# A change to a kernel

A Trainium2 kernel in raw Bass for eight cores. Each change is traced through the code before it is run; then its result is given, and at the end why.

## The inputs

The reference program's inputs, by name, type and shape, before any split over the cores:

~~~text
L0_attn_x: float32 [16, 2048, 1024]
L0_attn_W_r: float32 [1024, 1024]
L0_attn_W_k: float32 [1024, 1024]
L0_attn_W_v: float32 [1024, 1024]
L0_attn_W_w: float32 [1024, 1024]
L0_attn_W_o: float32 [1024, 1024]
L0_attn_u: float32 [16, 64]
L0_attn_tm_r: float32 [1024]
L0_attn_tm_k: float32 [1024]
L0_attn_tm_v: float32 [1024]
L0_attn_tm_w: float32 [1024]
L0_attn_ln_w: float32 [64]
L0_attn_ln_b: float32 [64]
L0_ffn_w_gate: float32 [4096, 1024]
L0_ffn_w_up: float32 [4096, 1024]
L0_ffn_w_down: float32 [1024, 4096]
~~~

## The kernel

This version passes the check below. Parts that the changes do not touch are left out, as marked.

~~~python
import contextlib
import numpy as np
import ml_dtypes
import concourse.bass as bass
import concourse.mybir as mybir
from concourse.bass_utils import run_bass_kernel_spmd
F32 = mybir.dt.float32
F16 = mybir.dt.float16
BF16 = mybir.dt.bfloat16
F8 = mybir.dt.float8e4
AF = mybir.ActivationFunctionType
ALU = mybir.AluOpType
AX = mybir.AxisListType
BQ, T, D, H, DH = 2, 2048, 1024, 16, 64
FF = 4096
NT = 16
SEQ = 8
NG = 32
EPS = 1e-5
RND = 1536.0
C4 = float(np.exp(1e-4))
MIXI = {"w": 0, "r": 1, "k": 2, "v": 3}
NCHUNK = 96
NSTG = 4
NNEG = 2
SUM_TILES = [14, 14, 14, 14, 14, 14, 12]
QNT_TILES = [12, 12, 12, 12, 12, 12, 12, 12]
Q0 = len(SUM_TILES)
LAG = 2
def build():
    nc = bass.Bass("TRN2", target_bir_lowering=False, dynamic_dma_scratch_size=2048)
    ext = lambda n, s, d=F32: nc.dram_tensor(n, s, d, kind="ExternalInput").ap()
    scr = lambda n, s, d: nc.dram_tensor(n, s, d, kind="Internal").ap()
    x_h = ext("x", [BQ * T, D])
    wf_h = {k: ext("w%st" % k, [D, D]) for k in "wrkvo"}
    wg_h, wu_h, wd_h = ext("wgt", [D, FF]), ext("wut", [D, FF]), ext("wdt", [FF, D])
    cf_h = ext("cf", [128, 306])
    cb_h = ext("cb", [128, 322], BF16)
    out_h = nc.dram_tensor("out", [BQ * T, D], F32, kind="ExternalOutput").ap()
    g8_h, u8_h, d8_h = scr("g8", [D, FF], F8), scr("u8", [D, FF], F8), scr("d8", [FF, D], F8)
    x1_h = scr("x1", [BQ * T, D], F32)
    es = contextlib.ExitStack()
    with es:
        def alloc(stack, name, shape, d):
            return stack.enter_context(nc.sbuf_tensor(name, shape, d))
        S = lambda name: es.enter_context(nc.semaphore(name))
        cf = alloc(es, "cf_s", [128, 306], F32)
        cb = alloc(es, "cb_s", [128, 322], BF16)
        wsc = alloc(es, "wsc", [128, 16], F32)
        acc = alloc(es, "acc", [128, NCHUNK], F32)
        ones, cmat, tm, up = cf[:, 0:128], cf[:, 128:258], cf[:, 258:290], cf[:, 290:298]
        lnw, lnb, eps_c, c4_c = [cf[:, 298 + i:299 + i] for i in range(4)]
        one_c = cf[:, 0:1]
        ident, bones = cb[:, 0:128], cb[:, 128:256]
        mstr, hsel = cb[:, 256:320], cb[:, 320:322]
        with contextlib.ExitStack() as ea:
            A = lambda n, s, d: alloc(ea, n, s, d)
            W = {k: A("W" + k, [128, 8, 1024], BF16) for k in "wrkvo"}
            xT = A("xT", [128, 8, 272], BF16)
            dx = A("dx", [128, 8, 256], BF16)
            mixb = [A("mix%d" % i, [128, 8, 256], BF16) for i in range(3)]
            lp = A("lp", [128, 2, 1024], F32)
            e1 = [A("e1_%d" % i, [128, 512], F32) for i in range(2)]
            e2 = [A("e2_%d" % i, [128, 8, 65], F32) for i in range(2)]
            ekb = [A("ek%d" % i, [128, 512], F32) for i in range(2)]
            xin = [A("xin%d" % i, [128, 1024], F32) for i in range(2)]
            xln = [A("xln%d" % i, [128, 1024], BF16) for i in range(2)]
            stg = [A("stg%d" % i, [128, 1024], F32) for i in range(NSTG)]
            neg = [A("neg%d" % i, [128, 1024], BF16) for i in range(NNEG)]
            q8 = [A("q8_%d" % i, [128, 1024], F8) for i in range(2)]
            rr = [A("rr%d" % i, [128, 8, 256], F32) for i in range(2)]
            rt = A("rt", [128, 8, 256], BF16)
            kt = A("kt", [128, 8, 256], BF16)
            re = [A("re%d" % i, [128, 2, 256], BF16) for i in range(2)]
            vv = A("vv", [128, 2, 1024], BF16)
            vb = A("vb", [128, 2, 1024], BF16)
            ktT = A("ktT", [128, 8, 2, 128], BF16)
            sf = [A("sf%d" % i, [128, 1024], BF16) for i in range(2)]
            st = [A("st%d" % i, [128, 512], BF16) for i in range(2)]
            st32 = A("st32", [128, 512], F32)
            osq = [A("osq%d" % i, [128, 512], BF16) for i in range(2)]
            rstd = A("rstd", [128, 512], F32)
            tt = A("tt", [128, 512], F32)
            on = A("on", [128, 8, 256], BF16)
            xr = [A("xres%d" % i, [128, 1024], F32) for i in range(2)]
            bS = A("bS", [128, 32], F32)
            hinv = A("hinv", [128, 32], F32)
            ftr = A("ftr", [128, 8, 4], F32)
            bst = A("bst", [128, 2, 12], F32)
            mv = A("mv", [128, 2, 2], F32)
            rsd = A("rsd", [128, 2], F32)
            nb = A("nb", [128, 2], F32)
            vsum = A("vsum", [128, 2, 16], F32)
        with contextlib.ExitStack() as eb:
            B = lambda n, s, d: alloc(eb, n, s, d)
            wg = B("wg_s", [128, 8, FF], F8)
            wu = B("wu_s", [128, 8, FF], F8)
            wd = B("wd_s", [128, 32, D], F8)
            x1 = [B("x1_%d" % i, [128, 1024], F32) for i in range(4)]
            hh = B("hh", [128, 1024], F32)
            hq = B("hq", [128, 1024], F16)
            hqb = B("hqb", [128, 1024], BF16)
            hqT = [B("hqT%d" % i, [128, 8, 128], BF16) for i in range(2)]
# ... lines 104 to 113 left out
            gu = [B("gu%d" % i, [128, FF], F32) for i in range(2)]
            gq = B("gq", [128, FF], F16)
            gqb = B("gqb", [128, FF], BF16)
            gqT = B("gqT", [128, 32, 128], BF16)
            sil = [B("sil%d" % i, [128, 512], F32) for i in range(2)]
        ps = es.enter_context(nc.psum_tensor("ps", [128, 4096], F32))
        def bank(b, k=1):
            return ps[:, b * 512:(b + k) * 512]
        q_c = [S("q_const%d" % i) for i in range(2)]
        q_W = {k: S("q_W" + k) for k in "wrko"}
        q_stg = [S("q_stg%d" % i) for i in range(NSTG)]
        q_xin = [S("q_xin%d" % i) for i in range(2)]
        q_T = [S("q_T%d" % i) for i in range(2)]
        q_ktT = [S("q_ktT%d" % i) for i in range(2)]
        q_xres = [S("q_xres%d" % i) for i in range(2)]
        q_x1st = [S("q_x1st%d" % i) for i in range(2)]
        q_q8 = [S("q_q8%d" % i) for i in range(2)]
        q_w8 = [S("q_w8%s" % i) for i in "gud"]
        q_x1 = [S("q_x1_%d" % i) for i in range(4)]
        q_out = [S("q_out%d" % i) for i in range(4)]
        s_lnr, s_xln, s_w, s_l, s_re, s_rr, s_E, s_ek, s_v, s_sq, s_rstd, s_abs = [
            S("s_" + k) for k in ("lnr", "xln", "w", "l", "re", "rr", "E", "ek", "v", "sq",
                                  "rstd", "abs")]
        v_lnst, v_nb, v_col, v_mix, v_kt, v_ak, v_b, v_st, v_mask, v_t1, v_on, v_x1 = [
            S("v_" + k) for k in ("lnst", "nb", "col", "mix", "kt", "ak", "b", "st", "mask",
                                  "t1", "on", "x1")]
        v_wv, v_abs, v_acc, v_thr, v_q8 = [S("v_" + k) for k in ("wv", "abs", "acc", "thr", "q8")]
        v_vb, g_neg = S("v_vb"), S("g_neg")
        p_w, p_r, p_args, p_k, p_b, p_v, p_o, p_sc, p_kv, p_far, p_av, p_var, p_wsum = [
            S("p_" + k) for k in ("w", "r", "args", "k", "b", "v", "o", "sc", "kv", "far",
                                  "av", "var", "wsum")]
        p_of = {"w": p_w, "r": p_r, "k": p_k, "v": p_v}
        (s_ln2, s_h, s_sil) = [S("s_" + k) for k in ("ln2", "h", "sil")]
        v_st2, v_nb2, v_gu, v_out = [S("v_" + k) for k in ("st2", "nb2", "gu", "out")]
        p_gate, p_up, p_dn = [S("p_" + k) for k in ("gate", "up", "dn")]
        v_gqb, v_hqb = S("v_gqb"), S("v_hqb")
        q_gT, q_hT = S("q_gT"), S("q_hT")
        def block(h, i):
            return h[(i // 4) * 128:(i // 4 + 1) * 128, (i % 4) * 1024:(i % 4 + 1) * 1024]
        def chunk_src(i):
            j, r = i // 32, i % 32
            return rows(wd_h, r) if j == 2 else block((wg_h, wu_h)[j], r)
        def chunk_dst(i):
            j, r = i // 32, i % 32
            return rows(d8_h, r) if j == 2 else block((g8_h, u8_h)[j], r)
        def rows(h, g):
            return h[g * 128:(g + 1) * 128, :]
        def mixbuf(kind, m):
            return mixb[(4 * m + MIXI[kind]) % 3]
        def wide(w):
            return w.rearrange("(k p) o -> p k o", p=128)
        def sum_range(n):
            a = sum(SUM_TILES[:max(n, 0)])
            return range(a, a + (SUM_TILES[n] if 0 <= n < Q0 else 0))
        def qnt_count(n):
            return QNT_TILES[n - Q0] if Q0 <= n < Q0 + len(QNT_TILES) else 0
        blk = es.enter_context(nc.Block())
        @blk.sync
        def _(sy):
            for i, (dst, src) in enumerate(((cf, cf_h), (cb, cb_h))):
                sy.dma_start(out=dst[:], in_=src).then_inc(q_c[i], 16)
            def load_x(m):
                for g in range(2):
                    if m >= 1:
                        sy.wait_ge(s_xln, 2 * (m - 1) + g + 1)
                    sy.dma_start(out=xin[g][:], in_=rows(x_h, 2 * m + g)).then_inc(q_xin[g], 16)
            def turn_x(m):
                sy.wait_ge(v_col, m + 1)
                for g in range(2):
                    sy.wait_ge(s_xln, 2 * m + g + 1)
                    sy.dma_start_transpose(out=xT[:, :, 16 + 128 * g:144 + 128 * g],
                                           in_=xln[g][:]).then_inc(q_T[g], 16)
            def turn_kt(m):
                for h in range(2):
                    sy.wait_ge(v_kt, 4 * m + 2 * h + 2)
                    if m >= 1:
                        sy.wait_ge(p_kv, 4 * m)
                    sy.dma_start_transpose(
                        out=ktT[:, 4 * h:4 * h + 4, :, :].rearrange("p a b c -> p (a b) c"),
                        in_=kt[:, 4 * h:4 * h + 4, :].rearrange("p a b -> p (a b)")
                        ).then_inc(q_ktT[h], 16)
            def load_xres(n):
                for g in range(2):
                    if n >= 1:
                        sy.wait_ge(q_x1st[g], 16 * n)
                    sy.dma_start(out=xr[g][:], in_=rows(x_h, 2 * n + g)).then_inc(q_xres[g], 16)
            def store_x1(n):
                for g in range(2):
                    sy.wait_ge(v_x1, 4 * n + 2 * g + 2)
                    sy.dma_start(out=rows(x1_h, 2 * n + g), in_=xr[g][:]).then_inc(q_x1st[g], 16)
# ... lines 204 to 218 left out
            for i in range(2):
                sy.wait_ge(q_x1st[i], 16 * NT)
                sy.wait_ge(q_q8[i], 16 * (NCHUNK // 2))
            sy.wait_ge(v_on, 4 * NT)
            sy.wait_ge(p_o, 4 * NT)
# ... lines 224 to 227 left out
            def tr_h(g):
                sy.wait_ge(v_hqb, g + 1)
                if g >= 2:
                    sy.wait_ge(p_up, 8 * (g - 1))
                sy.dma_start_transpose(out=hqT[g % 2][:], in_=hqb[:]).then_inc(q_hT, 16)
            def tr_g(g):
                sy.wait_ge(v_gqb, g + 1)
                if g >= 1:
                    sy.wait_ge(p_dn, g)
                sy.dma_start_transpose(out=gqT[:], in_=gqb[:]).then_inc(q_gT, 16)
# ... lines 238 to 254 left out
            sy.wait_ge(v_out, NG)
            sy.dma_start(out=rows(out_h, NG - 1), in_=x1[(NG - 1) % 4][:]
                         ).then_inc(q_out[(NG - 1) % 4], 16)
            for i in range(4):
                sy.wait_ge(q_out[i], 16 * (NG // 4))
        @blk.gpsimd
        def _(gp):
            def stage(j, src):
                gp.dma_start(out=stg[j % NSTG][:], in_=src).then_inc(q_stg[j % NSTG], 16)
            def staged(j):
                gp.wait_ge(q_stg[j % NSTG], 16 * (j // NSTG + 1))
            def sum_free(i):
                if i < 0:
                    gp.wait_ge(v_wv, 8 + i + 1)
                elif i % 2:
                    gp.wait_ge(v_abs, i // 2 + 1)
                else:
                    gp.wait_ge(s_abs, i // 2 + 1)
            def cut(i):
                staged(8 + NCHUNK + i)
                if i >= NNEG:
                    gp.wait_ge(v_q8, i - NNEG + 1)
                gp.tensor_scalar(neg[i % NNEG][:], stg[i % NSTG][:],
                                 wsc[:, 3 + i // 32:4 + i // 32], None, ALU.is_lt
                                 ).then_inc(g_neg, 1)
            def put(i):
                gp.wait_ge(v_q8, i + 1)
                gp.dma_start(out=chunk_dst(i), in_=q8[i % 2][:]).then_inc(q_q8[i % 2], 16)
                if i + NSTG < NCHUNK:
                    stage(8 + NCHUNK + i + NSTG, chunk_src(i + NSTG))
            gp.dma_start(out=W["w"][:], in_=wide(wf_h["w"])).then_inc(q_W["w"], 16)
            gp.dma_start(out=W["r"][:], in_=wide(wf_h["r"])).then_inc(q_W["r"], 16)
            for c in range(NSTG):
                stage(c, rows(wf_h["v"], c))
            gp.dma_start(out=W["k"][:], in_=wide(wf_h["k"])).then_inc(q_W["k"], 16)
            for c in range(NSTG, 8):
                gp.wait_ge(v_wv, c - NSTG + 1)
                stage(c, rows(wf_h["v"], c))
            gp.dma_start(out=W["o"][:], in_=wide(wf_h["o"])).then_inc(q_W["o"], 16)
            for n in range(NT):
                for i in sum_range(n):
                    sum_free(i - NSTG)
                    stage(8 + i, chunk_src(i))
                if n == Q0:
                    for i in range(NSTG):
                        sum_free(NCHUNK - NSTG + i)
                        stage(8 + NCHUNK + i, chunk_src(i))
                    gp.wait_ge(v_thr, 1)
                a = sum(QNT_TILES[:max(n - Q0, 0)])
                for i in range(a, a + qnt_count(n)):
                    cut(i)
                    if i >= LAG:
                        put(i - LAG)
                if n + 1 == Q0 + len(QNT_TILES):
                    for i in range(NCHUNK - LAG, NCHUNK):
                        put(i)
        @blk.scalar
        def _(sc):
            sums = [0]
            def sum_chunk(n):
                i = sums[0]
                if i in sum_range(n):
                    sc.wait_ge(q_stg[i % NSTG], 16 * ((8 + i) // NSTG + 1))
                    sc.activation(stg[i % NSTG][:], stg[i % NSTG][:], AF.Abs,
                                  accum_out=acc[:, i:i + 1]).then_inc(s_abs, 1)
                    sums[0] += 2
            def ln_rstd(m):
                sc.wait_ge(v_lnst, m + 1)
                sc.activation(rsd[:], mv[:, :, 1], AF.Ln, bias=eps_c)
                sc.drain()
                sc.activation(rsd[:], rsd[:], AF.Exp, scale=-0.5).then_inc(s_lnr, 1)
            def ln_apply(m):
                sc.wait_ge(v_nb, m + 1)
                for g in range(2):
                    if m >= 1:
                        sc.wait_ge(q_T[g], 16 * m)
                    sc.activation(xln[g][:], xin[g][:], AF.Identity, bias=nb[:, g:g + 1],
                                  scale=rsd[:, g:g + 1]).then_inc(s_xln, 1)
            def w_evac(m, u):
                g, hf = u // 2, u % 2
                sc.wait_ge(p_w, 4 * m + u + 1)
                if u == 0 and m >= 1:
                    sc.wait_ge(p_args, 8 * m)
                sc.activation(lp[:, g, hf * 512:(hf + 1) * 512], bank(u % 2), AF.Exp, scale=-1.0
                              ).then_inc(s_w, 1)
                if hf:
                    sc.drain()
                    sc.activation(lp[:, g, :], lp[:, g, :], AF.Ln, bias=c4_c, scale=C4
                                  ).then_inc(s_l, 1)
            def r_evac(m, u):
                sc.wait_ge(p_r, 4 * m + u + 1)
                if u == 0 and m >= 2:
                    sc.wait_ge(v_on, 4 * (m - 1))
                sc.activation(rr[m % 2][:, 2 * u:2 * u + 2, :].rearrange("p a b -> p (a b)"),
                              bank(u % 2), AF.Exp, scale=-1.0).then_inc(s_re, 1)
            def r_fin(m, h):
                r = rr[m % 2][:, 4 * h:4 * h + 4, :].rearrange("p a b -> p (a b)")
                sc.drain()
                sc.activation(r, r, AF.Ln, bias=one_c)
                sc.drain()
                sc.activation(r, r, AF.Exp, scale=-1.0).then_inc(s_rr, 1)
            def decay(m, rc):
                p = rc // 2
                sc.wait_ge(p_args, 8 * m + rc + 1)
                if rc % 2 == 0 and 4 * m + p >= 2:
                    sc.wait_ge(v_ak, 4 * m + p - 1)
                a = bank(2 + rc % 2)[:, 0:260].rearrange("p (c t) -> p c t", t=65)
                h = rc % 2
                sc.activation(e1[p % 2][:, h * 256:(h + 1) * 256].rearrange("p (c t) -> p c t", t=64),
                              a[:, :, 0:64], AF.Exp)
                sc.activation(e2[p % 2][:, 4 * h:4 * h + 4, :], a, AF.Exp, scale=-1.0
                              ).then_inc(s_E, 1)
            def ek(m, p):
                sc.wait_ge(p_k, 4 * m + p + 1)
                for h in range(2):
                    sc.activation(ekb[p % 2][:, h * 256:(h + 1) * 256],
                                  bank(4 + p % 2)[:, h * 256:(h + 1) * 256], AF.Exp,
                                  bias=up[:, 2 * p + h:2 * p + h + 1]).then_inc(s_ek, 1)
            def v_evac(m, u):
                g, hf = u // 2, u % 2
                sc.wait_ge(p_v, 4 * m + u + 1)
                if u == 0 and m >= 1:
                    sc.wait_ge(p_av, 4 * m)
                    sc.wait_ge(v_vb, 2 * m)
                sc.activation(vv[:, g, hf * 512:(hf + 1) * 512], bank(u % 2), AF.Copy
                              ).then_inc(s_v, 1)
            def square(n, c):
                sc.wait_ge(p_av, 4 * n + c + 1)
                if 4 * n + c >= 2:
                    sc.wait_ge(p_var, 4 * n + c - 1)
                sc.activation(osq[c % 2][:], bank(6 + c % 2), AF.Square).then_inc(s_sq, 1)
            def rs(n, c):
                k = 4 * n + c
                sc.wait_ge(p_var, k + 1)
                if k >= 1:
                    sc.wait_ge(v_t1, k)
                sc.activation(rstd[:], bank(5), AF.Ln, bias=eps_c, scale=1.0 / DH)
                sc.drain()
                sc.activation(rstd[:], rstd[:], AF.Exp, scale=-0.5).then_inc(s_rstd, 1)
            def unit(m, i):
                if m < NT:
                    if i < 4:
                        w_evac(m, i)
                    else:
                        r_evac(m, i - 4)
                    if i == 5:
                        r_fin(m, 0)
            def part_a(n):
                for c in range(4):
                    unit(n + 1, 2 * c)
                    if c >= 1:
                        rs(n, c - 1)
                    square(n, c)
                    unit(n + 1, 2 * c + 1)
                    if c < 3:
                        sum_chunk(n)
                rs(n, 3)
            def part_b(n):
                m = n + 1
                if m < NT:
                    for p in range(4):
                        decay(m, 2 * p)
                        decay(m, 2 * p + 1)
                        if p == 0:
                            r_fin(m, 1)
                        ek(m, p)
                        sum_chunk(n)
                    for u in range(4):
                        v_evac(m, u)
                    if m + 2 < NT:
                        ln_rstd(m + 2)
                        ln_apply(m + 2)
            for i in range(2):
                sc.wait_ge(q_c[i], 16)
            ln_rstd(0)
            ln_apply(0)
            for i in range(8):
                unit(0, i)
            ln_rstd(1)
            ln_apply(1)
            part_b(-1)
            for n in range(NT):
                part_a(n)
                part_b(n)
            def ln2(g):
                sc.wait_ge(v_st2, g + 1)
                sc.activation(rs2[:, 0:1], mv2[:, 1:2], AF.Ln, bias=eps_c)
                sc.drain()
                sc.activation(rs2[:, 1:2], rs2[:, 0:1], AF.Exp, scale=-0.5).then_inc(s_ln2, 1)
            def h_apply(g):
                sc.wait_ge(v_nb2, g + 1)
                sc.activation(hh[:], x1[g % 4][:], AF.Identity, bias=nb2[:, 0:1],
                              scale=rs2[:, 1:2]).then_inc(s_h, 1)
            def silu(g, fc):
                k = 8 * g + fc
                sc.wait_ge(p_gate, k + 1)
                if k >= 2:
                    sc.wait_ge(v_gu, k - 1)
                sc.activation(sil[fc % 2][:], bank(fc % 2), AF.Silu,
                              scale=dqg[:, g % 2:g % 2 + 1]).then_inc(s_sil, 1)
            for g in range(2):
                ln2(g)
# ... lines 457 to 459 left out
            for g in range(NG):
                for fc in range(8):
                    if g + 1 < NG:
                        silu(g + 1, fc)
                    if fc == 2 and g + 2 < NG:
                        ln2(g + 2)
                    if fc == 4 and g + 2 < NG:
                        h_apply(g + 2)
        @blk.vector
        def _(v):
            qn = [0, 0]
            sums = [1]
            def sum_chunk(n):
                i = sums[0]
                if i in sum_range(n):
                    v.wait_ge(q_stg[i % NSTG], 16 * ((8 + i) // NSTG + 1))
                    v.tensor_reduce(acc[:, i:i + 1], stg[i % NSTG][:], axis=AX.X, op=ALU.add,
                                    apply_absolute_value=True).then_inc(v_abs, 1)
                    sums[0] += 2
            def q_chunk(n, last=False):
                if not last:
                    sum_chunk(n)
                    if qn[1] >= qnt_count(n):
                        return
                    qn[1] += 1
                    if n == Q0 and qn[1] <= LAG:
                        return
                i = qn[0]
                v.wait_ge(g_neg, i + 1)
                if i >= 2:
                    v.wait_ge(q_q8[i % 2], 16 * (i // 2))
                v.scalar_tensor_tensor(q8[i % 2][:], stg[i % NSTG][:], wsc[:, i // 32:i // 32 + 1],
                                       neg[i % NNEG][:], ALU.is_gt, ALU.subtract, saturate=False
                                       ).then_inc(v_q8, 1)
                qn[0] += 1
            def center_v():
                for c in range(8):
                    v.wait_ge(q_stg[c % NSTG], 16 * (c // NSTG + 1))
                    w3 = stg[c % NSTG][:].rearrange("p (h j) -> p h j", j=64)
                    v.reduce_sum(vsum[:, c % 2, :], w3, axis=AX.X)
                    v.drain()
                    v.scalar_tensor_tensor(W["v"][:, c, :].rearrange("p (h j) -> p h j", j=64),
                                           vsum[:, c % 2, :].unsqueeze(2).broadcast_to((128, 16, 64)),
                                           -1.0 / 64, w3, ALU.mult, ALU.add).then_inc(v_wv, 1)
            def w_total():
                v.wait_ge(s_abs, NCHUNK // 2)
                v.drain()
                v.reduce_sum(wsc[:, 12:15], acc[:].rearrange("p (j c) -> p j c", j=3), axis=AX.X
                             ).then_inc(v_acc, 1)
            def w_scales():
                v.wait_ge(p_wsum, 1)
                v.tensor_scalar(wsc[:, 9:12], ps[:, 7 * 512:7 * 512 + 3], 1.0 / (FF * D), 1e-5,
                                ALU.mult, ALU.max)
                v.drain()
                v.tensor_scalar(wsc[:, 0:3], wsc[:, 9:12], 0.5, None, ALU.mult)
                v.tensor_scalar(wsc[:, 3:6], wsc[:, 9:12], -0.5, None, ALU.mult)
                v.tensor_scalar(wsc[:, 6:9], wsc[:, 9:12], 1.0 / 127.0, None, ALU.mult)
                v.drain()
                v.engine_nop().then_inc(v_thr, 1)
            def ln_stats(m):
                for g in range(2):
                    v.wait_ge(q_xin[g], 16 * (m + 1))
                    for hf in range(2):
                        v.bn_stats(bst[:, g, 6 * hf:6 * hf + 6], xin[g][:, 512 * hf:512 * (hf + 1)])
                v.drain()
                v.bn_aggr(mv[:, 0, :], bst[:, 0, :])
                v.bn_aggr(mv[:, 1, :], bst[:, 1, :])
                v.drain()
                v.engine_nop().then_inc(v_lnst, 1)
            def ln_nb(m):
                v.wait_ge(s_lnr, m + 1)
                if m >= 1:
                    v.wait_ge(s_xln, 2 * m)
                v.scalar_tensor_tensor(nb[:], mv[:, :, 0], -1.0, rsd[:], ALU.mult, ALU.mult
                                       ).then_inc(v_nb, 1)
            def column(m):
                if m % SEQ == 0:
                    v.memset(xT[:, :, 15:16], 0.0).then_inc(v_col, 1)
                else:
                    v.tensor_copy(xT[:, :, 15:16], xT[:, :, 271:272]).then_inc(v_col, 1)
            def delta(m):
                for g in range(2):
                    v.wait_ge(q_T[g], 16 * (m + 1))
                v.tensor_sub(dx[:], xT[:, :, 16:272], xT[:, :, 15:271])
                v.drain()
            def mix(kind, m, a, b):
                i = MIXI[kind]
                if 4 * m + i >= 3 and a == 0:
                    pk, pn = "wrkv"[(4 * m + i - 3) % 4], (4 * m + i - 3) // 4
                    v.wait_ge(p_of[pk], 4 * (pn + 1))
                dst = mixbuf(kind, m)
                for dc in range(a, b):
                    v.scalar_tensor_tensor(dst[:, dc, :], dx[:, dc, :],
                                           tm[:, i * 8 + dc:i * 8 + dc + 1],
                                           xT[:, dc, 15:271], ALU.mult, ALU.add
                                           ).then_inc(v_mix, 1)
# ... lines 556 to 576 left out
            def factors():
                h3 = hinv[:].rearrange("p (a b) -> p a b", b=4)
                v.drain()
                v.tensor_mul(ftr[:, :, 1:4], h3[:, :, 0:3], h3[:, :, 1:4])
                v.tensor_copy(ftr[:, :, 0:1], h3[:, :, 0:1])
                v.drain()
            def b_copy(m):
                v.wait_ge(p_b, 4 * m + 4)
                if m >= 1:
                    v.wait_ge(v_vb, 2 * m)
                v.tensor_copy(bS[:], bank(6)[:, 0:32]).then_inc(v_b, 1)
            def times_b(m):
                v.wait_ge(v_b, m + 1)
                if m >= 1:
                    v.wait_ge(p_av, 4 * m)
                for g in range(2):
                    v.wait_ge(s_v, 4 * m + 2 * g + 2)
                    v.tensor_tensor(
                        vb[:, g, :].rearrange("p (h j) -> p h j", j=64),
                        vv[:, g, :].rearrange("p (h j) -> p h j", j=64),
                        bS[:, 16 * g:16 * g + 16].unsqueeze(2).broadcast_to((128, 16, 64)),
                        ALU.mult).then_inc(v_vb, 1)
            def by_head(t):
                return t.rearrange("p (a b) -> p a b", a=8)
# ... lines 601 to 619 left out
            def mask(n, g):
                v.wait_ge(p_sc, 2 * n + g + 1)
                if n >= 1:
                    v.wait_ge(p_av, 4 * (n - 1) + 2 * g + 2)
                v.tensor_mul(sf[g][:].rearrange("p (h t) -> p h t", t=64),
                             bank(2, 2).rearrange("p (h t) -> p h t", t=64),
                             mstr.unsqueeze(1).broadcast_to((128, 16, 64))).then_inc(v_mask, 1)
            def norm1(n, c):
                v.wait_ge(s_rstd, 4 * n + c + 1)
                if 4 * n + c >= 1:
                    v.wait_ge(v_on, 4 * n + c)
                v.scalar_tensor_tensor(tt[:], bank(6 + c % 2), lnw, rstd[:], ALU.mult, ALU.mult
                                       ).then_inc(v_t1, 1)
            def norm2(n, c):
                if c == 0 and n >= 1:
                    v.wait_ge(p_o, 4 * n)
                v.wait_ge(v_t1, 4 * n + c + 1)
                v.scalar_tensor_tensor(on[:, :, c * 64:(c + 1) * 64], by_head(tt[:]), lnb,
                                       rr[n % 2][:, :, c * 64:(c + 1) * 64], ALU.add, ALU.mult
                                       ).then_inc(v_on, 1)
            def o_add(n, u):
                g, hf = u // 2, u % 2
                v.wait_ge(p_o, 4 * n + u + 1)
                if hf == 0:
                    v.wait_ge(q_xres[g], 16 * (n + 1))
                cols = slice(hf * 512, (hf + 1) * 512)
                v.tensor_add(xr[g][:, cols], xr[g][:, cols], bank(u % 2)).then_inc(v_x1, 1)
            def part_a(n):
                m = n + 1
                if n == Q0:
                    w_total()
                state(n, 0)
                mask(n, 0)
                for c in range(4):
# ... lines 654 to 658 left out
                    kind, a = "kkvv"[c], 4 * (c % 2)
                    if m < NT:
                        mix(kind, m, a, a + 2)
                    if c >= 1:
                        norm2(n, c - 1)
                    if m < NT:
                        mix(kind, m, a + 2, a + 4)
                    if n == Q0 and c == 0:
                        w_scales()
                    q_chunk(n)
                if m + 1 < NT:
                    v.drain()
                    column(m + 1)
            def part_b(n):
                m = n + 1
                if m < NT:
                    ak_pair(m, 0)
                if n >= 0:
                    norm1(n, 3)
                    norm2(n, 3)
                if m < NT:
                    q_chunk(n)
                    for p in range(1, 4):
                        ak_pair(m, p)
                        q_chunk(n)
                    factors()
                    b_copy(m)
                    if m + 2 < NT:
                        ln_stats(m + 2)
                    q_chunk(n)
                    if m + 1 < NT:
                        delta(m + 1)
                        mix("w", m + 1, 0, 8)
                    if m + 2 < NT:
                        ln_nb(m + 2)
                if n >= 0:
                    for u in range(4):
                        o_add(n, u)
                        if m + 1 < NT:
                            mix("r", m + 1, 2 * u, 2 * u + 2)
                        if u < 3:
                            q_chunk(n)
                elif m + 1 < NT:
                    mix("r", m + 1, 0, 8)
                if m < NT:
                    times_b(m)
                if n + 1 == Q0 + len(QNT_TILES):
                    for i in range(LAG):
                        q_chunk(n, True)
                qn[1] = 0
            for i in range(2):
                v.wait_ge(q_c[i], 16)
            ln_stats(0)
            ln_nb(0)
            column(0)
            delta(0)
            mix("w", 0, 0, 8)
# ... lines 716 to 727 left out
            def stats2(g):
                v.wait_ge(q_x1[g % 4], 16 * (g // 4 + 1))
                v.bn_stats(bst2[:, 0:6], x1[g % 4][:, 0:512])
                v.bn_stats(bst2[:, 6:12], x1[g % 4][:, 512:1024])
                v.drain()
                v.bn_aggr(mv2[:], bst2[:]).then_inc(v_st2, 1)
            def nbias2(g):
                v.wait_ge(s_ln2, g + 1)
                v.scalar_tensor_tensor(nb2[:, 0:1], mv2[:, 0:1], -1.0, rs2[:, 1:2], ALU.mult,
                                       ALU.mult).then_inc(v_nb2, 1)
            def h_quant(g):
                i = g % 2
# ... lines 740 to 753 left out
                v.drain()
                v.tensor_scalar(hqb[:], hq[:], -RND, None, ALU.add).then_inc(v_hqb, 1)
            def prod(g, fc):
                k = 8 * g + fc
                v.wait_ge(p_up, k + 1)
                v.wait_ge(s_sil, k + 1)
                dst = gu[g % 2][:, fc * 512:(fc + 1) * 512]
                v.scalar_tensor_tensor(dst, bank(2 + fc % 2), dqu[:, g % 2:g % 2 + 1],
                                       sil[fc % 2][:], ALU.mult, ALU.mult).then_inc(v_gu, 1)
                v.drain()
                v.reduce_max(gmx[:, fc:fc + 1], dst, axis=AX.X, apply_absolute_value=True)
            def g_quant(g):
# ... lines 766 to 781 left out
                v.drain()
                v.tensor_scalar(gqb[:], gq[:], -RND, None, ALU.add).then_inc(v_gqb, 1)
            def final(g):
                v.wait_ge(p_dn, g + 1)
                v.scalar_tensor_tensor(x1[g % 4][:], bank(4, 2), dqd[:, g % 2:g % 2 + 1],
                                       x1[g % 4][:], ALU.mult, ALU.add).then_inc(v_out, 1)
            for g in range(2):
                stats2(g)
# ... lines 790 to 808 left out
        def _(t):
# ... lines 810 to 846 left out
            def unit(m, i):
                if m < NT:
                    if i < 4:
                        w_unit(m, i)
                    else:
                        r_unit(m, i - 4)
            def args(m, rc):
                if rc == 0:
                    t.wait_ge(s_l, 2 * (m + 1))
                if rc >= 2:
                    t.wait_ge(s_E, 8 * m + rc - 1)
                elif m >= 1:
                    t.wait_ge(v_mask, 2 * m)
                for g in range(2):
                    i = t.matmul(bank(2 + rc % 2)[:, g * 130:(g + 1) * 130],
                                 lp[:, g, rc * 128:(rc + 1) * 128], cmat, start=True, stop=True)
                i.then_inc(p_args, 1)
# ... lines 864 to 884 left out
            def b_pair(m, p):
                t.wait_ge(v_ak, 4 * m + p + 1)
                if p == 0 and m >= 1:
                    t.wait_ge(v_t1, 4 * (m - 1) + 3)
                for h in range(2):
                    for g in range(2):
                        c = 16 * g + 2 * (2 * p + h)
                        i = t.matmul(bank(6)[:, c:c + 2], re[p % 2][:, h, g * 128:(g + 1) * 128],
                                     hsel, start=True, stop=True)
                i.then_inc(p_b, 1)
# ... lines 895 to 927 left out
            def part(b, rb, h):
                return ps[rb:rb + 64, b * 512 + h * 64:b * 512 + (h + 1) * 64]
# ... lines 930 to 958 left out
            def av(n, c):
                g, rb = c // 2, 64 * (c % 2)
                tok = slice(c * 64, (c + 1) * 64)
                t.wait_ge(v_mask, 2 * n + g + 1)
                t.wait_ge(v_vb, 2 * n + g + 1)
                if c == 0:
                    t.wait_ge(v_b, n + 1)
# ... lines 966 to 969 left out
                if n == Q0 and c == 1:
                    t.wait_ge(v_thr, 1)
                far = 64 - rb
                def carried(hp, rc):
                    return t.matmul(part(6 + c % 2, hp, rc),
                                    st[c % 2][hp:hp + 64, rc * 64:rc * 64 + 64],
                                    rt[hp:hp + 64, rc, tok], start=(rc == 0), stop=False,
                                    tile_position=(hp, hp))
                def within(hp, rc):
                    h = slice((2 * rc + hp // 64) * 64, (2 * rc + hp // 64 + 1) * 64)
                    t.matmul(part(6 + c % 2, hp, rc), vv[rb:rb + 64, g, h],
                             sf[g][rb:rb + 64, hp * 8 + rc * 64:hp * 8 + rc * 64 + 64],
                             start=False, stop=False, tile_position=(rb, hp))
                    return t.matmul(part(6 + c % 2, hp, rc), vb[rb:rb + 64, g, h],
                                    ident[rb:rb + 64, rb:rb + 64], start=False, stop=(rc == 7),
                                    tile_position=(rb, hp))
                for rc in range(8):
# ... lines 987 to 990 left out
                    within(rb, rc)
                t.wait_ge(p_far, 4 * n + c + 1)
                for rc in range(8):
                    i = within(far, rc)
                i.then_inc(p_av, 1)
            def var(n, c):
                t.wait_ge(s_sq, 4 * n + c + 1)
                if c >= 1:
                    t.wait_ge(s_rstd, 4 * n + c)
                t.matmul(bank(5), bones, osq[c % 2][:], start=True, stop=True).then_inc(p_var, 1)
            def w_sums():
                t.wait_ge(v_acc, 1)
                t.wait_ge(v_t1, 4 * Q0)
                t.matmul(ps[:, 7 * 512:7 * 512 + 3], ones, wsc[:, 12:15], start=True, stop=True
                         ).then_inc(p_wsum, 1)
            def part_a(n):
                front(n, 0)
                for c in range(4):
                    kv(n, c)
                    if n == Q0 and c == 0:
                        w_sums()
                    unit(n + 1, 2 * c)
# ... lines 1013 to 1019 left out
            def part_b(n):
                m = n + 1
                if m < NT:
                    args(m, 0)
                    args(m, 1)
                    for p in range(4):
                        k_pair(m, p)
                        if p < 3:
                            args(m, 2 * p + 2)
                            args(m, 2 * p + 3)
                        if p >= 1:
                            b_pair(m, p - 1)
                    v_unit(m, 0)
                    b_pair(m, 3)
                    for u in range(1, 4):
                        v_unit(m, u)
                if n >= 0:
                    for u in range(4):
                        o_unit(n, u)
# ... lines 1039 to 1044 left out
            def gate_up(g, fc):
                k = 8 * g + fc
                if fc == 0:
                    t.wait_ge(q_hT, 16 * (g + 1))
                if k >= 2:
                    t.wait_ge(v_gu, k - 1)
                for b, w, done in ((fc % 2, wg, p_gate), (2 + fc % 2, wu, p_up)):
                    for kc in range(8):
                        i = t.matmul(bank(b), hqT[g % 2][:, kc, :],
                                     w[:, kc, fc * 512:(fc + 1) * 512],
                                     start=(kc == 0), stop=(kc == 7))
                    i.then_inc(done, 1)
            def down(g):
                t.wait_ge(q_gT, 16 * (g + 1))
                if g >= 1:
                    t.wait_ge(v_out, g)
                for hf in range(2):
                    for kc in range(32):
                        i = t.matmul(bank(4 + hf), gqT[:, kc, :],
                                     wd[:, kc, hf * 512:(hf + 1) * 512],
                                     start=(kc == 0), stop=(kc == 31))
                i.then_inc(p_dn, 1)
# ... lines 1067 to 1072 left out
            for g in range(NG):
# ... lines 1074 to 1076 left out
                down(g)
    return nc
def _prep_inputs(ip):
    f = lambda k: np.asarray(ip[k], np.float32)
    x = f("L0_attn_x")
    cf = np.zeros((128, 306), np.float32)
    cf[:, 0:128] = 1.0
    s = np.arange(128)[:, None]
    for j in range(2):
        t = np.arange(65)[None, :]
        cf[:, 128 + 65 * j:193 + 65 * j] = (s // 64 == j) * np.where(s % 64 >= t, 0.5, -0.5)
    for m, k in enumerate(["tm_w", "tm_r", "tm_k", "tm_v"]):
        cf[:, 258 + 8 * m:266 + 8 * m] = f("L0_attn_" + k).reshape(8, 128).T
    cf[:, 290:298] = f("L0_attn_u").reshape(8, 128).T
    cf[:, 298] = np.tile(f("L0_attn_ln_w"), 2)
    cf[:, 299] = np.tile(f("L0_attn_ln_b"), 2)
    cf[:, 300], cf[:, 301] = EPS, C4
    cb = np.zeros((128, 322), np.float32)
    cb[:, 0:128] = np.eye(128)
    cb[:, 128:256] = s // 64 == np.arange(128)[None, :] // 64
    cb[:, 256:320] = np.arange(64)[None, :] > s % 64
    cb[:, 320:322] = s // 64 == np.arange(2)[None, :]
    tr = lambda k: np.ascontiguousarray(f(k).T)
    base = {
        "wwt": tr("L0_attn_W_w"), "wrt": tr("L0_attn_W_r"), "wkt": tr("L0_attn_W_k"),
        "wvt": tr("L0_attn_W_v"), "wot": tr("L0_attn_W_o"),
        "wgt": tr("L0_ffn_w_gate"), "wut": tr("L0_ffn_w_up"), "wdt": tr("L0_ffn_w_down"),
        "cf": cf, "cb": cb.astype(ml_dtypes.bfloat16),
    }
    return [dict(base, x=np.ascontiguousarray(x[2 * c:2 * c + 2]).reshape(BQ * T, D))
            for c in range(8)]
def kernel(**inputs):
    in_maps = _prep_inputs(inputs)
    nc = build()
    res = run_bass_kernel_spmd(nc, in_maps, core_ids=list(range(8)))
    return np.concatenate([r["out"].reshape(BQ, T, D) for r in res.results], axis=0
                          ).astype(np.float32)
~~~

## The check

Each version is built for the chip and then run in the instruction-level simulator with its race detector on. The run must end, and the outputs must be finite and agree with the reference within bounds. A version can fail by a data race, a semaphore race, a deadlock, NaN or inf, wrong values, a read of memory that it has not written, or a refusal by the build. The simulator fills memory that was never written with NaN and refuses most reads of bytes that still belong to an earlier tile. The race detector takes semaphore waits and drains, with what follows from them, as order. Queue order serves between TensorE's matmuls and transposes, except in the row-tile case below; on another engine it does not order a compute instruction's write after an earlier compute instruction's read, whatever the distance. It also counts as data races, when nothing orders them, two engines on one PSUM bank and 32-partition quadrant, reads included; two matmuls from different row tiles of one tiling mode into one bank and quadrant; and two Pool instructions in which different Q7 cores both read or both write the same 16 partitions, the cores being counted from each operand's start partition. A wait on an engine's compute instruction covers its earlier compute instructions. Most reads of SBUF or PSUM bytes last written under another tensor's name are refused, padding included.

## Change 1, to the kernel above

~~~diff
--- before.py
+++ after.py
@@ -22,7 +22,7 @@
 MIXI = {"w": 0, "r": 1, "k": 2, "v": 3}
 NCHUNK = 96
 NSTG = 4
-NNEG = 2
+NRND = 3
 SUM_TILES = [14, 14, 14, 14, 14, 14, 12]
 QNT_TILES = [12, 12, 12, 12, 12, 12, 12, 12]
 Q0 = len(SUM_TILES)
@@ -47,10 +47,9 @@
         cf = alloc(es, "cf_s", [128, 306], F32)
         cb = alloc(es, "cb_s", [128, 322], BF16)
         wsc = alloc(es, "wsc", [128, 16], F32)
-        acc = alloc(es, "acc", [128, NCHUNK], F32)
         ones, cmat, tm, up = cf[:, 0:128], cf[:, 128:258], cf[:, 258:290], cf[:, 290:298]
         lnw, lnb, eps_c, c4_c = [cf[:, 298 + i:299 + i] for i in range(4)]
-        one_c = cf[:, 0:1]
+        one_c, rnd_c, neg_c = cf[:, 0:1], cf[:, 302:303], cf[:, 303:304]
         ident, bones = cb[:, 0:128], cb[:, 128:256]
         mstr, hsel = cb[:, 256:320], cb[:, 320:322]
         with contextlib.ExitStack() as ea:
@@ -66,7 +65,7 @@
             xin = [A("xin%d" % i, [128, 1024], F32) for i in range(2)]
             xln = [A("xln%d" % i, [128, 1024], BF16) for i in range(2)]
             stg = [A("stg%d" % i, [128, 1024], F32) for i in range(NSTG)]
-            neg = [A("neg%d" % i, [128, 1024], BF16) for i in range(NNEG)]
+            rw = [A("rw%d" % i, [128, 1024], F16) for i in range(NRND)]
             q8 = [A("q8_%d" % i, [128, 1024], F8) for i in range(2)]
             rr = [A("rr%d" % i, [128, 8, 256], F32) for i in range(2)]
             rt = A("rt", [128, 8, 256], BF16)
@@ -78,7 +77,7 @@
             sf = [A("sf%d" % i, [128, 1024], BF16) for i in range(2)]
             st = [A("st%d" % i, [128, 512], BF16) for i in range(2)]
             st32 = A("st32", [128, 512], F32)
-            osq = [A("osq%d" % i, [128, 512], BF16) for i in range(2)]
+            osq = A("osq", [128, 512], BF16)
             rstd = A("rstd", [128, 512], F32)
             tt = A("tt", [128, 512], F32)
             on = A("on", [128, 8, 256], BF16)
@@ -90,7 +89,8 @@
             mv = A("mv", [128, 2, 2], F32)
             rsd = A("rsd", [128, 2], F32)
             nb = A("nb", [128, 2], F32)
-            vsum = A("vsum", [128, 2, 16], F32)
+            acc = q8[0][:].bitcast(F32)
+            vsum = q8[1][:].bitcast(F32)[:, 0:32].rearrange("p (a h) -> p a h", a=2)
         with contextlib.ExitStack() as eb:
             B = lambda n, s, d: alloc(eb, n, s, d)
             wg = B("wg_s", [128, 8, FF], F8)
@@ -138,7 +138,7 @@
             S("v_" + k) for k in ("lnst", "nb", "col", "mix", "kt", "ak", "b", "st", "mask",
                                   "t1", "on", "x1")]
         v_wv, v_abs, v_acc, v_thr, v_q8 = [S("v_" + k) for k in ("wv", "abs", "acc", "thr", "q8")]
-        v_vb, g_neg = S("v_vb"), S("g_neg")
+        v_vb, v_rw, s_rw, s_q8 = [S(k) for k in ("v_vb", "v_rw", "s_rw", "s_q8")]
         p_w, p_r, p_args, p_k, p_b, p_v, p_o, p_sc, p_kv, p_far, p_av, p_var, p_wsum = [
             S("p_" + k) for k in ("w", "r", "args", "k", "b", "v", "o", "sc", "kv", "far",
                                   "av", "var", "wsum")]
@@ -261,8 +261,6 @@
         def _(gp):
             def stage(j, src):
                 gp.dma_start(out=stg[j % NSTG][:], in_=src).then_inc(q_stg[j % NSTG], 16)
-            def staged(j):
-                gp.wait_ge(q_stg[j % NSTG], 16 * (j // NSTG + 1))
             def sum_free(i):
                 if i < 0:
                     gp.wait_ge(v_wv, 8 + i + 1)
@@ -270,18 +268,13 @@
                     gp.wait_ge(v_abs, i // 2 + 1)
                 else:
                     gp.wait_ge(s_abs, i // 2 + 1)
-            def cut(i):
-                staged(8 + NCHUNK + i)
-                if i >= NNEG:
-                    gp.wait_ge(v_q8, i - NNEG + 1)
-                gp.tensor_scalar(neg[i % NNEG][:], stg[i % NSTG][:],
-                                 wsc[:, 3 + i // 32:4 + i // 32], None, ALU.is_lt
-                                 ).then_inc(g_neg, 1)
+            def refill(i):
+                if i + NSTG < NCHUNK:
+                    gp.wait_ge(s_rw, i + 1)
+                    stage(8 + NCHUNK + i + NSTG, chunk_src(i + NSTG))
             def put(i):
-                gp.wait_ge(v_q8, i + 1)
+                gp.wait_ge(s_q8, i + 1)
                 gp.dma_start(out=chunk_dst(i), in_=q8[i % 2][:]).then_inc(q_q8[i % 2], 16)
-                if i + NSTG < NCHUNK:
-                    stage(8 + NCHUNK + i + NSTG, chunk_src(i + NSTG))
             gp.dma_start(out=W["w"][:], in_=wide(wf_h["w"])).then_inc(q_W["w"], 16)
             gp.dma_start(out=W["r"][:], in_=wide(wf_h["r"])).then_inc(q_W["r"], 16)
             for c in range(NSTG):
@@ -299,10 +292,9 @@
                     for i in range(NSTG):
                         sum_free(NCHUNK - NSTG + i)
                         stage(8 + NCHUNK + i, chunk_src(i))
-                    gp.wait_ge(v_thr, 1)
                 a = sum(QNT_TILES[:max(n - Q0, 0)])
                 for i in range(a, a + qnt_count(n)):
-                    cut(i)
+                    refill(i)
                     if i >= LAG:
                         put(i - LAG)
                 if n + 1 == Q0 + len(QNT_TILES):
@@ -310,7 +302,7 @@
                         put(i)
         @blk.scalar
         def _(sc):
-            sums = [0]
+            sums, qn = [0], [0, 0]
             def sum_chunk(n):
                 i = sums[0]
                 if i in sum_range(n):
@@ -318,6 +310,28 @@
                     sc.activation(stg[i % NSTG][:], stg[i % NSTG][:], AF.Abs,
                                   accum_out=acc[:, i:i + 1]).then_inc(s_abs, 1)
                     sums[0] += 2
+            def q_chunk(n):
+                if qn[1] >= qnt_count(n):
+                    return
+                i = qn[0]
+                if i == 0:
+                    sc.wait_ge(v_thr, 1)
+                sc.wait_ge(q_stg[i % NSTG], 16 * ((8 + NCHUNK + i) // NSTG + 1))
+                if i >= NRND:
+                    sc.wait_ge(s_q8, i - NRND + 1)
+                sc.activation(rw[i % NRND][:], stg[i % NSTG][:], AF.Identity, bias=rnd_c,
+                              scale=wsc[:, i // 32:i // 32 + 1]).then_inc(s_rw, 1)
+                if i >= LAG:
+                    q_put(i - LAG)
+                qn[0] += 1
+                qn[1] += 1
+            def q_put(i):
+                sc.wait_ge(v_rw, i + 1)
+                if i >= 2:
+                    sc.wait_ge(q_q8[i % 2], 16 * (i // 2))
+                sc.activation(q8[i % 2][:], rw[i % NRND][:], AF.Identity, bias=neg_c,
+                              saturate=False
+                              ).then_inc(s_q8, 1)
             def ln_rstd(m):
                 sc.wait_ge(v_lnst, m + 1)
                 sc.activation(rsd[:], mv[:, :, 1], AF.Ln, bias=eps_c)
@@ -380,9 +394,9 @@
                               ).then_inc(s_v, 1)
             def square(n, c):
                 sc.wait_ge(p_av, 4 * n + c + 1)
-                if 4 * n + c >= 2:
-                    sc.wait_ge(p_var, 4 * n + c - 1)
-                sc.activation(osq[c % 2][:], bank(6 + c % 2), AF.Square).then_inc(s_sq, 1)
+                if 4 * n + c >= 1:
+                    sc.wait_ge(p_var, 4 * n + c)
+                sc.activation(osq[:], bank(6 + c % 2), AF.Square).then_inc(s_sq, 1)
             def rs(n, c):
                 k = 4 * n + c
                 sc.wait_ge(p_var, k + 1)
@@ -408,6 +422,7 @@
                     unit(n + 1, 2 * c + 1)
                     if c < 3:
                         sum_chunk(n)
+                    q_chunk(n)
                 rs(n, 3)
             def part_b(n):
                 m = n + 1
@@ -419,11 +434,17 @@
                             r_fin(m, 1)
                         ek(m, p)
                         sum_chunk(n)
+                        q_chunk(n)
                     for u in range(4):
                         v_evac(m, u)
+                        q_chunk(n)
                     if m + 2 < NT:
                         ln_rstd(m + 2)
                         ln_apply(m + 2)
+                if n + 1 == Q0 + len(QNT_TILES):
+                    for i in range(NCHUNK - LAG, NCHUNK):
+                        q_put(i)
+                qn[1] = 0
             for i in range(2):
                 sc.wait_ge(q_c[i], 16)
             ln_rstd(0)
@@ -485,12 +506,9 @@
                     if n == Q0 and qn[1] <= LAG:
                         return
                 i = qn[0]
-                v.wait_ge(g_neg, i + 1)
-                if i >= 2:
-                    v.wait_ge(q_q8[i % 2], 16 * (i // 2))
-                v.scalar_tensor_tensor(q8[i % 2][:], stg[i % NSTG][:], wsc[:, i // 32:i // 32 + 1],
-                                       neg[i % NNEG][:], ALU.is_gt, ALU.subtract, saturate=False
-                                       ).then_inc(v_q8, 1)
+                v.wait_ge(s_rw, i + 1)
+                v.tensor_scalar(rw[i % NRND][:], rw[i % NRND][:], RND - 1.0, RND + 1.0, ALU.max,
+                                ALU.min).then_inc(v_rw, 1)
                 qn[0] += 1
             def center_v():
                 for c in range(8):
@@ -504,15 +522,14 @@
             def w_total():
                 v.wait_ge(s_abs, NCHUNK // 2)
                 v.drain()
-                v.reduce_sum(wsc[:, 12:15], acc[:].rearrange("p (j c) -> p j c", j=3), axis=AX.X
+                v.reduce_sum(wsc[:, 12:15], acc[:, 0:NCHUNK].rearrange("p (j c) -> p j c", j=3), axis=AX.X
                              ).then_inc(v_acc, 1)
             def w_scales():
                 v.wait_ge(p_wsum, 1)
                 v.tensor_scalar(wsc[:, 9:12], ps[:, 7 * 512:7 * 512 + 3], 1.0 / (FF * D), 1e-5,
                                 ALU.mult, ALU.max)
                 v.drain()
-                v.tensor_scalar(wsc[:, 0:3], wsc[:, 9:12], 0.5, None, ALU.mult)
-                v.tensor_scalar(wsc[:, 3:6], wsc[:, 9:12], -0.5, None, ALU.mult)
+                v.reciprocal(wsc[:, 0:3], wsc[:, 9:12])
                 v.tensor_scalar(wsc[:, 6:9], wsc[:, 9:12], 1.0 / 127.0, None, ALU.mult)
                 v.drain()
                 v.engine_nop().then_inc(v_thr, 1)
@@ -997,7 +1014,7 @@
                 t.wait_ge(s_sq, 4 * n + c + 1)
                 if c >= 1:
                     t.wait_ge(s_rstd, 4 * n + c)
-                t.matmul(bank(5), bones, osq[c % 2][:], start=True, stop=True).then_inc(p_var, 1)
+                t.matmul(bank(5), bones, osq[:], start=True, stop=True).then_inc(p_var, 1)
             def w_sums():
                 t.wait_ge(v_acc, 1)
                 t.wait_ge(v_t1, 4 * Q0)
@@ -1090,7 +1107,7 @@
     cf[:, 290:298] = f("L0_attn_u").reshape(8, 128).T
     cf[:, 298] = np.tile(f("L0_attn_ln_w"), 2)
     cf[:, 299] = np.tile(f("L0_attn_ln_b"), 2)
-    cf[:, 300], cf[:, 301] = EPS, C4
+    cf[:, 300], cf[:, 301], cf[:, 302], cf[:, 303] = EPS, C4, RND, -RND
     cb = np.zeros((128, 322), np.float32)
     cb[:, 0:128] = np.eye(128)
     cb[:, 128:256] = s // 64 == np.arange(128)[None, :] // 64
~~~

### Trace

1. The diff, hunk by hunk.
- `NNEG = 2` becomes `NRND = 3`.
- `acc` loses its own tensor; `rnd_c` and `neg_c` are cf columns 302 and 303.
- `neg` (BF16, 2 slots) becomes `rw` (F16, 3 slots).
- `osq` goes from two buffers to one.
- `acc` and `vsum` become F32 views of `q8[0]` and `q8[1]`.
- Semaphore `g_neg` goes; `v_rw`, `s_rw`, `s_q8` come.
- gpsimd: `staged` and `cut` go, `refill` comes, `put` waits on `s_q8`, and the `v_thr` wait goes.
- scalar: `q_chunk` and `q_put` are added, called in part_a (4 per tile) and part_b (4 + 4), with a tail at n = 14; `square` waits on `p_var` one step tighter.
- vector: `q_chunk` now clamps `rw` in place; `w_total` reads `acc[:, 0:NCHUNK]`; `w_scales` takes a reciprocal.
- tensor: `var` reads the single `osq`. Host: cf 302 and 303 are filled.

2. Do the views stay inside their buffers and get written before they are read? `q8` has 1024 F8 elements, so 1024 bytes or 256 F32 columns. `acc` uses 96 of them, and `vsum` uses 32 of `q8[1]`. Columns of `acc` are written by the Abs activation and by `tensor_reduce` before `w_total`, which waits `s_abs` at 48 and drains its own engine. The first overwrite of `q8[0]` is `q_put(0)`, which waits `v_rw` at 1. That increment comes from a vector instruction after `w_total` and after all of `center_v`, and a wait covers earlier instructions of that engine. The aliasing is ordered by `sc.wait_ge(v_rw, i + 1)`.

3. Is the arithmetic the same ternary rule? `rw` is w/s + 1536 in F16, whose spacing between 1024 and 2048 is 1. The clamp to 1535..1537 and the bias of -1536 give -1, 0 or 1. A tie at 1536.5 goes to the even 1536, matching the strict `is_gt`. FP32 spacing near 1536 is about 1.2e-4, so values within about 6e-5 above a half may flip to 0. That is a few weights in 100,000, which is small. The host fills columns 302 and 303 of a 306-column array, next to 301, and the scalar engine waits `q_c` before any use.

4. Is the single `osq` safe? `square(n, c)` waits `p_var` at 4n + c, which is the completion of the previous `var`, its only reader. The scalar stream has already passed `rs(n, c-1)`, which needs that same count, so no new cycle arises. The wait `sc.wait_ge(p_var, 4 * n + c)` closes it.

5. Do the slots of `stg`, `rw` and `q8` hold? `refill(i)` waits `s_rw` at i + 1, the only reader of `stg[i % 4]` in this phase, before staging chunk i + 4. For i = 3, `rw[0]` is reused after `s_q8` reaches 1, which is `q_put(0)`, issued in scalar call 2. At i = 50 the wait is `s_q8` at 48, met by `q_put(47)` in call 49. For `q8`, `q_put(2)` waits `q_q8[0]` at 16, from `put(0)`, issued after `refill(2)`, which needs `s_rw` at 3; call 2 gives that before `q_put(0)`. The last, `q_put(95)`, waits `q_q8[1]` at 752, from `put(93)`, issued in the gpsimd loop at i = 95. The data waits are complete.

6. Call counts. Scalar, per tile 7 to 14: 4 in part_a, one per p and one per u in part_b, so 12, calls S0 to S11. Vector: 4 in part_a, one after `norm2(n, 3)` (V4), three after `ak_pair(m, 1..3)` (V5 to V7), one after `ln_stats(m + 2)` (V8), three in the `o_add` loop (V9 to V11), so 12. At n = Q0 the vector returns on its first two calls (`qn[1] <= LAG`), so call Vk clamps chunk k - 2. Scalar call Sk issues activation k and then `q_put(k - 2)`. Hence Sk needs Vk finished, a wait from scalar on vector at the same call index.

7. Can scalar call S0 at n = 7 wait on `v_thr` safely? Before it the scalar has done `unit(8, 0)`, `square(7, 0)` and `unit(8, 1)`. The vector's printed path to `w_scales` is `w_total` and `mix("k")`, then `p_wsum`. The tensor's `w_sums` follows `kv(7, 0)` and waits `v_acc` and `v_t1` at 28. None of the printed waits needs a scalar instruction after S0. Part of part_a, `state` and `kv` is left out; nothing printed makes a cycle here.

8. In part_a, does Sc ever wait on something the vector can only reach with later scalar work? S3 follows `rs(n, 2)`, `square(n, 3)` and `unit(n + 1, 7)`. V3 follows `norm1(n, 2)`, whose `s_rstd` comes from `rs(n, 2)`, already issued, and `norm2(n, 2)`. This holds for the printed lines.

9. Part_b, first half. S4 follows `decay(m, 0)`, `decay(m, 1)` and `ek(m, 0)`; V4 follows `ak_pair(m, 0)`, `norm1(n, 3)` and `norm2(n, 3)`, fed by `rs(n, 3)`, issued earlier. S5 to S7 follow `ek(m, p)` and pair with `ak_pair(m, p)`. S8 follows `v_evac(m, 0)`; V8 needs `b_copy` (`p_b` at 4m + 4, issued by the tensor after `v_unit(m, 0)`) and `ln_stats(m + 2)`, whose load waits on `ln_apply(m + 1)` from the tile before. These close.

10. Part_b, second half, n = 7, m = 8. Scalar order: `v_evac(8, 1)`, then S9: activation 9, then `q_put(7)`, which executes `sc.wait_ge(v_rw, i + 1)`, so `v_rw` at 8. Only after S11 does the scalar reach
`if m + 2 < NT: ln_rstd(m + 2)`, that is `ln_rstd(10)`.
Vector order after V8 (chunk 6, `v_rw` = 7): `delta(9)`, `mix("w", 9, 0, 8)`, then `ln_nb(10)`, then the `o_add` loop with V9 (chunk 7, `v_rw` = 8).

11. Does `ln_nb(10)` need the later scalar work? Its first line is `v.wait_ge(s_lnr, m + 1)`, so `s_lnr` at 11. `s_lnr` rises once per `ln_rstd`: calls 0 and 1 at the start, then 2 in `part_b(-1)`, up to 9 in `part_b(6)`. That is 10 increments before `part_b(7)` reaches `ln_rstd(10)`. So the vector stops at `s_lnr` 10 of 11 and never reaches V9, while the scalar stops at `v_rw` 7 of 8 and never reaches `ln_rstd(10)`.

12. Could a spare chunk break the cycle? The vector has made calls V0 to V8, two of them skipped, so it has seven increments of `v_rw`. No other instruction increments `v_rw` in the printed code, and only `ln_rstd` increments `s_lnr`. The old scalar stream had no wait on the quantizing vector work, so it reached `ln_rstd` unaided; the new `q_put` adds that edge.

13. Other places: the new `saturate=False` on a scalar activation has no operand in PSUM and an F8 output in SBUF; the Trainium skill does not say whether that flag is allowed there. The reciprocal runs on VectorE, as the Trainium skill's ScalarE page directs ("ScalarE: Activation LUTs").

14. Weighing: the data ordering and the values come out sound. The wait cycle between scalar `q_put(7)` and vector `ln_nb(10)` at tile 7 follows from program order alone and is met on every schedule. The forecast is a hang at tile 7, with a small residual chance that the build refuses an operand earlier.

Verdict before the run: it deadlocks (chance of passing: 3 in 100).

### Result

The version deadlocked.

~~~text
DeadlockException: Deadlock detected!
simulate(): machine quiescent with 5 timeline(s) still parked — deadlock:
  Core 0: DVE waits for ACT, ACT waits for DVE.
  Core 0: DVE is stuck at I-6384 (EventSemaphore, just before kernel.py:550): s_lnr (Sem133) is 10 and must be >= 11. ACT I-2550 (Activation, kernel.py:339) would add 1, but comes 22 instructions after I-2528, where ACT is stuck; 5 more instructions would add to it.
  Core 0: ACT is stuck at I-2528 (EventSemaphore, just before kernel.py:332): v_rw (Sem163) is 7 and must be >= 8. DVE I-6394 (TensorScalarPtr, kernel.py:510) would add 1, but comes 10 instructions after I-6384, where DVE is stuck; 88 more instructions would add to it.
  Core 0: SP is stuck at I-250 (EventSemaphore, just before kernel.py:203): v_x1 (Sem156) is 28 and must be >= 30. DVE I-6389 (TensorTensor, kernel.py:663) would add 1, but comes 5 instructions after I-6384, where DVE is stuck; 35 more instructions would add to it.
  Core 0: PL is stuck at I-988 (EventSemaphore, just before kernel.py:277): s_q8 (Sem165) is 7 and must be >= 8. ACT I-2530 (Activation, kernel.py:332) would add 1, but comes 2 instructions after I-2528, where ACT is stuck; 88 more instructions would add to it.
  Core 0: PE is stuck at I-15691 (EventSemaphore, just before kernel.py:941): s_v (Sem141) is 34 and must be >= 35. ACT I-2532 (Activation, kernel.py:393) would add 1, but comes 4 instructions after I-2528, where ACT is stuck; 29 more instructions would add to it.
~~~

## Trying a fix

Steps 10 and 11 found this fault: DVE lacks `s_lnr` 11 and ACT lacks `v_rw` 8. A repair must let ACT issue `ln_rstd(m + 2)` and `ln_apply(m + 2)` before any `q_put` that needs a clamp behind `ln_nb(m + 2)`; moving the ACT chunks leaves DVE's order alone.

~~~diff
--- before.py
+++ after.py
@@ -438,8 +438,9 @@
                     for u in range(4):
                         v_evac(m, u)
-                        q_chunk(n)
                     if m + 2 < NT:
                         ln_rstd(m + 2)
                         ln_apply(m + 2)
+                    for u in range(4):
+                        q_chunk(n)
                 if n + 1 == Q0 + len(QNT_TILES):
                     for i in range(NCHUNK - LAG, NCHUNK):
~~~

`ln_rstd(10)` needs `ln_stats(10)`, and the vector call before `ln_nb(10)` clamps chunk 6, already rounded in the scalar's `ek` loop. After `ln_apply(10)` the remaining clamps need the vector's `o_add` and `mix` work and `s_rw` for their chunks, which the scalar raises ahead of the `q_put` that waits for each clamp. Each tile keeps twelve calls, so buffer counts stand. The left-out `state` and sync lines could still close a cycle in tiles 8 to 14, and value errors or races after tile 7 were hidden; both look unlikely. Chance of passing: 85 in 100.

The patched version passed the check.

The run confirms that the moved calls end the hang and that tiles 8 to 14 hold, though the patched version was not run on a chip. The patch cures the fault. The try asked for more than the message shows to be needed: `ln_nb(m + 2)` waits on `ln_rstd(m + 2)` and not on `ln_apply(m + 2)`, and moving the vector's later clamps ahead of `ln_nb(m + 2)` could also break this cycle; neither was run. The patch gives up the spacing of the four chunk calls between the `v_evac` calls. The first of them could stay there, since its clamp precedes `ln_nb(m + 2)`; that variant is not proven.

## Why change 1 failed

The rule comes from the code and the message: two in-order streams deadlock when each waits for an increment that stands behind the other's wait. Before the change the scalar stream had no direct wait on quantizing work, so it did not stop in front of `ln_rstd(10)` for a chunk that the vector takes only after `ln_nb(10)`. A chip would hang too (not run); the Trainium skill's page "Debugging Trainium Hangs" lists unsatisfiable semaphore waits as a cause.

The trace in hindsight. The verdict was right, and steps 10 and 11 decided it. Step 7 gives the vector's printed path to `w_scales` without `mask(n, 0)`, whose waits on `p_sc` and `p_av` are printed; its conclusion stands. The stuck PE count also agrees: `s_v` at 34 is 4·8 + 2, so `v_evac(8, 1)` was done, where step 10 places the tenth scalar call. PL's `s_q8` at 7 matches `q_put(0)` to `q_put(6)`.

The first result settles step 13's doubt, because the build accepted `saturate=False` on the activation, and step 7's, because the run got past the first scalar call at `v_thr`. Step 7 rested partly on left-out lines of `state`, `kv` and `part_a`, and step 8 on those of `part_a`. The patched version's pass bears out step 8 for the later tiles. It also shows that the buffer order of steps 2, 4 and 5 passes the race detector and that the values of step 3 stay within the bounds.

To carry over. When work moves to another in-order engine and hands chunks back and forth, pair each waiting call with the call on the other engine that raises its count, and check that no such wait stands ahead of an instruction that the other engine needs before that call.
